# A change to a kernel

A Trainium2 kernel in Tile for eight cores. Each change is traced through the code before it is run; then its result is given, and at the end why.

## The inputs

The reference program's inputs, by name, type and shape, before any split over the cores:

~~~text
x: bfloat16 [2708, 256]
adj: bfloat16 [2708, 2708]
L0_gnn_gat_W: bfloat16 [3, 256, 256]
L0_gnn_gat_a: bfloat16 [3, 512, 1]
L0_gnn_edge_Wih: bfloat16 [768, 256]
L0_gnn_edge_Whh: bfloat16 [768, 256]
L0_gnn_edge_bih: bfloat16 [768]
L0_gnn_edge_bhh: bfloat16 [768]
L0_gnn_node_Wih: bfloat16 [768, 256]
L0_gnn_node_Whh: bfloat16 [768, 256]
L0_gnn_node_bih: bfloat16 [768]
L0_gnn_node_bhh: bfloat16 [768]
L1_gnn_W: bfloat16 [256, 256]
L1_gnn_a_src: bfloat16 [4, 64]
L1_gnn_a_dst: bfloat16 [4, 64]
L1_gnn_bias: bfloat16 [256]
~~~

## The kernel

This version passes the check below. Parts that the changes do not touch are left out, as marked.

~~~python
import numpy as np
import ml_dtypes
import concourse.bass as bass
from concourse import mybir
F32 = mybir.dt.float32
BF = mybir.dt.bfloat16
ALU = mybir.AluOpType
AF = mybir.ActivationFunctionType
AX = mybir.AxisListType
ET = mybir.EngineType
N, H = 2708, 256
R, S, SP, P = 8, 339, 352, 115
TO = (0, 112, 224)
TW = (112, 112, 115)
GROUPS = [list(range(8))]
START = [338 * r + r // 2 for r in range(R)]
TINY = 1e-37
CSH = 40.0
DELTA = 1e-30
BIG = 1e38
PC = 264
def input_shard_spec():
    return {}
def kdim(r, t):
    return 114 if (r % 2 == 0 and t == 2) else TW[t]
def ov(ap):
    (rs, _), inner = ap.ap[0], ap.ap[1]
    return bass.AP(ap.tensor, ap.offset, [[rs, P], [112 * rs, 3], list(inner)])
E_LO, E_HI, SMAX = -30.0, 110.0, 24.0
W_, ST_ = 116, 108
def safe_path(tc, ins, out):
    nc = tc.nc
    x, adj = ins["x"], ins["adj"]
    jts = [(j * 128, min(128, N - j * 128)) for j in range((N + 127) // 128)]
    NJ = len(jts)
    er_d = nc.dram_tensor("sf_er", [6, N], F32)
    ns_d = nc.dram_tensor("sf_ns", [N, 256], BF)
    x1_d = nc.dram_tensor("sf_x1", [N, 256], F32)
    h1_d = nc.dram_tensor("sf_h1", [N, 256], BF)
    ss_d = nc.dram_tensor("sf_ss", [4, N], F32)
    sd_d = nc.dram_tensor("sf_sd", [N, 4], F32)
    bf = ml_dtypes.bfloat16
    eye_d = nc.inline_tensor(np.eye(128, dtype=np.float32).astype(bf), name="sf_eye")
    nI_d = nc.inline_tensor((1 - np.eye(128)).astype(np.float32).astype(bf), name="sf_neye")
    def load_rows(dst, src2d):
        nf = N // 128
        nc.sync.dma_start(out=dst[:, 0:nf, :], in_=src2d[0:nf * 128, :].rearrange("(j p) c -> p j c", p=128))
        nc.sync.dma_start(out=dst[0:N - nf * 128, nf, :], in_=src2d[nf * 128:N, :])
    def layer_norm(sp, v, name):
        st = sp.tile([W_, 6], F32, name=name + "st")
        mv = sp.tile([W_, 2], F32, name=name + "mv")
        nc.vector.bn_stats(out=st[:], in_=v)
        nc.vector.bn_aggr(out=mv[:], in_=st[:])
        sd = sp.tile([W_, 1], F32, name=name + "sd")
        nc.vector.tensor_scalar(out=sd[:], in0=mv[:, 1:2], scalar1=1e-5, scalar2=None, op0=ALU.add)
        nc.scalar.activation(out=sd[:], in_=sd[:], func=AF.Sqrt)
        nc.vector.reciprocal(out=sd[:], in_=sd[:])
        nc.vector.tensor_scalar(out=v, in0=v, scalar1=mv[:, 0:1], scalar2=sd[:], op0=ALU.subtract, op1=ALU.mult)
    def transp(sp, pp, src, name):
        t = sp.tile([128, 2, W_], BF, name=name)
        for fb in range(2):
            p_ = pp.tile([128, 128], BF, tag="t", bufs=2, name="p_")
            nc.tensor.transpose(p_[:, 0:W_], src[:, fb * 128:(fb + 1) * 128], idb[0:W_, 0:W_])
            nc.vector.tensor_copy(out=t[:, fb, :], in_=p_[:, 0:W_])
        return t
    with tc.sbuf_pool(name="sf0", bufs=1) as s0:
        idb = s0.tile([128, 128], BF, name="idb")
        nc.sync.dma_start(out=idb[:], in_=eye_d[:, :])
        nid = s0.tile([128, 128], BF, name="nid")
        nc.sync.dma_start(out=nid[:], in_=nI_d[:, :])
        def masked_rows(sp, i0, de=None):
            a = sp.tile([W_, N], BF, name="a")
            nc.sync.dma_start(out=a[:], in_=adj[bass.ds(i0, W_), :])
            if de is not None:
                blk = sp.tile([W_, W_], F32, name="blk")
                nc.vector.tensor_tensor(out=blk[:], in0=a[:, bass.ds(i0, W_)], in1=idb[0:W_, 0:W_], op=ALU.mult)
                nc.vector.tensor_reduce(out=de, in_=blk[:], axis=AX.X, op=ALU.add)
            nc.vector.tensor_tensor(out=a[:, bass.ds(i0, W_)], in0=a[:, bass.ds(i0, W_)], in1=nid[0:W_, 0:W_], op=ALU.mult)
            return a
        with tc.sbuf_pool(name="sf1", bufs=1) as s1:
            hW = s1.tile([128, NJ, 768], BF, name="hW")
            with tc.sbuf_pool(name="sf2", bufs=1) as s2, tc.psum_pool(name="sfp", bufs=1) as pp:
                hA = s2.tile([128, NJ, 256], BF, name="hA")
                load_rows(hA, x)
                gW = s2.tile([128, 3, 2, 256], BF, name="gW")
                nc.sync.dma_start(out=gW[:].rearrange("p k b o -> p (k b) o"), in_=ins["L0_gnn_gat_W"].rearrange("k f o -> (k f) o").rearrange("(c p) o -> p c o", p=128))
                ga = s2.tile([128, 3, 512], BF, name="ga")
                nc.gpsimd.dma_start(out=ga[:], in_=ins["L0_gnn_gat_a"].rearrange("k o u -> k (o u)").partition_broadcast(128))
                U = s2.tile([128, NJ, 12], BF, name="U")
                with tc.For_i(0, NJ, 1) as j:
                    hj = s2.tile([128, 256], BF, name="hj")
                    nc.vector.tensor_copy(out=hj[:], in_=hA[:, bass.ds(j, 1), :].rearrange("p a c -> p (a c)"))
                    hjT = s2.tile([128, 2, 128], BF, name="hjT")
                    for fb in range(2):
                        p_ = pp.tile([128, 128], BF, tag="t", bufs=2, name="p_")
                        nc.tensor.transpose(p_[:], hj[:, fb * 128:(fb + 1) * 128], idb[:])
                        nc.vector.tensor_copy(out=hjT[:, fb, :], in_=p_[:])
                    uf = s2.tile([128, 6], F32, name="uf")
                    ub = s2.tile([128, 12], BF, name="ub")
                    w3 = s2.tile([128, 768], BF, name="w3")
                    for k in range(3):
                        q = pp.tile([128, 256], F32, tag="q", bufs=2, name="q")
                        for fb in range(2):
                            nc.tensor.matmul(q[:], hjT[:, fb, :], gW[:, k, fb, :], start=(fb == 0), stop=(fb == 1))
                        nc.vector.tensor_copy(out=w3[:, k * 256:(k + 1) * 256], in_=q[:])
                        for sgn in range(2):
                            tmp = s2.tile([128, 256], F32, name="tmp")
                            nc.vector.tensor_tensor(out=tmp[:], in0=q[:], in1=ga[:, k, sgn * 256:(sgn + 1) * 256], op=ALU.mult)
                            nc.vector.tensor_reduce(out=uf[:, sgn * 3 + k:sgn * 3 + k + 1], in_=tmp[:], axis=AX.X, op=ALU.add)
                    nc.vector.tensor_copy(out=ub[:, 0:6], in_=uf[:])
                    nc.vector.tensor_tensor(out=ub[:, 6:12], in0=uf[:], in1=ub[:, 0:6], op=ALU.subtract)
                    nc.vector.tensor_copy(out=hW[:, bass.ds(j, 1), :].rearrange("p a c -> p (a c)"), in_=w3[:])
                    nc.vector.tensor_copy(out=U[:, bass.ds(j, 1), :].rearrange("p a c -> p (a c)"), in_=ub[:])
                with tc.For_i(0, N - W_ + 1, ST_) as i0:
                    a = masked_rows(s2, i0)
                    e_ps = pp.tile([W_, 24], F32, name="e_ps")
                    n_ps = pp.tile([W_, 256], F32, name="n_ps")
                    for j, (j0, w) in enumerate(jts):
                        p_ = pp.tile([128, 128], BF, tag="t", bufs=2, name="p_")
                        nc.tensor.transpose(p_[0:w, 0:W_], a[:, j0:j0 + w], idb[0:W_, 0:W_])
                        at = s2.tile([128, 3, W_], BF, tag="at", bufs=2, name="at")
                        nc.vector.tensor_copy(out=at[0:w, 0, :], in_=p_[0:w, 0:W_])
                        nc.vector.tensor_scalar(out=at[0:w, 1, :], in0=at[0:w, 0, :], scalar1=0.0, scalar2=None, op0=ALU.is_gt)
                        nc.vector.tensor_scalar(out=at[0:w, 2, :], in0=at[0:w, 0, :], scalar1=0.0, scalar2=None, op0=ALU.is_lt)
                        for g in range(2):
                            nc.tensor.matmul(e_ps[:, g * 12:(g + 1) * 12], at[0:w, 1 + g, :], U[0:w, j, :], start=(j == 0 and g == 0), stop=(j == NJ - 1), skip_group_check=True)
                        nc.tensor.matmul(n_ps[:], at[0:w, 0, :], hA[0:w, j, :], start=(j == 0), stop=(j == NJ - 1))
                    es_ = s2.tile([W_, 24], F32, name="es_")
                    nc.vector.tensor_copy(out=es_[:], in_=e_ps[:])
                    ev = es_[:].rearrange("p (g l s k) -> p g l s k", g=2, l=2, s=2)
                    sm = s2.tile([W_, 2, 2, 3], F32, name="sm")
                    nc.vector.tensor_tensor(out=sm[:], in0=ev[:, :, 0, :, :], in1=ev[:, :, 1, :, :], op=ALU.add)
                    ee = s2.tile([W_, 2, 3], F32, name="ee")
                    nc.vector.tensor_tensor(out=ee[:, 0, :], in0=sm[:, 0, 0, :], in1=sm[:, 1, 1, :], op=ALU.add)
                    nc.vector.tensor_tensor(out=ee[:, 1, :], in0=sm[:, 1, 0, :], in1=sm[:, 0, 1, :], op=ALU.add)
                    el = s2.tile([W_, 2, 3], F32, name="el")
                    nc.vector.scalar_tensor_tensor(out=el[:], in0=ee[:], scalar=0.2, in1=ee[:], op0=ALU.mult, op1=ALU.max)
                    for c in range(6):
                        nc.sync.dma_start(out=er_d[c:c + 1, bass.ds(i0, W_)].rearrange("a p -> p a"), in_=el[:].rearrange("p g k -> p (g k)")[:, c:c + 1])
                    nsb = s2.tile([W_, 256], BF, name="nsb")
                    nc.vector.tensor_copy(out=nsb[:], in_=n_ps[:])
                    nc.sync.dma_start(out=ns_d[bass.ds(i0, W_), :], in_=nsb[:])
            with tc.sbuf_pool(name="sf3", bufs=1) as s3, tc.psum_pool(name="sfq", bufs=1) as pp:
                WT = {}
                for nm in ("edge_Wih", "edge_Whh", "node_Wih", "node_Whh"):
                    wn = s3.tile([128, 6, 256], BF, tag="wn", name="wn")
                    nc.sync.dma_start(out=wn[:], in_=ins["L0_gnn_" + nm].rearrange("(b p) f -> p b f", p=128))
                    wt = s3.tile([128, 2, 768], BF, name="w_" + nm)
                    for fb in range(2):
                        for ob in range(6):
                            p_ = pp.tile([128, 128], BF, tag="t", bufs=2, name="p_")
                            nc.tensor.transpose(p_[:], wn[:, ob, fb * 128:(fb + 1) * 128], idb[:])
                            nc.vector.tensor_copy(out=wt[:, fb, ob * 128:(ob + 1) * 128], in_=p_[:])
                    WT[nm] = wt
                bias = s3.tile([128, 4, 768], BF, name="bias")
                for i, nm in enumerate(("edge_bih", "edge_bhh", "node_bih", "node_bhh")):
                    nc.gpsimd.dma_start(out=bias[:, i, :], in_=ins["L0_gnn_" + nm][:].partition_broadcast(128))
                W1 = s3.tile([128, 2, 256], BF, name="W1")
                nc.sync.dma_start(out=W1[:], in_=ins["L1_gnn_W"].rearrange("(b p) o -> p b o", p=128))
                a1 = s3.tile([128, 2, 256], BF, name="a1")
                nc.gpsimd.dma_start(out=a1[:, 0, :], in_=ins["L1_gnn_a_src"].rearrange("h c -> (h c)").partition_broadcast(128))
                nc.gpsimd.dma_start(out=a1[:, 1, :], in_=ins["L1_gnn_a_dst"].rearrange("h c -> (h c)").partition_broadcast(128))
                with tc.For_i(0, N - W_ + 1, ST_) as i0:
                    de = s3.tile([W_, 1], F32, name="de")
                    a = masked_rows(s3, i0, de[:])
                    pos = s3.tile([W_, N], BF, name="pos")
                    neg = s3.tile([W_, N], BF, name="neg")
                    nc.vector.tensor_scalar(out=pos[:], in0=a[:], scalar1=0.0, scalar2=None, op0=ALU.is_gt)
                    nc.vector.tensor_scalar(out=neg[:], in0=a[:], scalar1=0.0, scalar2=None, op0=ALU.is_lt)
                    es = s3.tile([W_, 256], F32, name="es")
                    for k in range(3):
                        v = s3.tile([W_, N], F32, name="v")
                        er = s3.tile([W_, N], F32, name="er")
                        nc.gpsimd.dma_start(out=er[:], in_=er_d[k, :].partition_broadcast(W_))
                        nc.vector.tensor_tensor(out=v[:], in0=pos[:], in1=er[:], op=ALU.mult)
                        er2 = s3.tile([W_, N], F32, name="er2")
                        nc.gpsimd.dma_start(out=er2[:], in_=er_d[3 + k, :].partition_broadcast(W_))
                        nc.vector.tensor_tensor(out=er2[:], in0=neg[:], in1=er2[:], op=ALU.mult)
                        nc.vector.tensor_tensor(out=v[:], in0=v[:], in1=er2[:], op=ALU.add)
                        nc.vector.tensor_tensor(out=er2[:], in0=pos[:], in1=neg[:], op=ALU.add)
                        nc.vector.tensor_scalar(out=er2[:], in0=er2[:], scalar1=-1.0, scalar2=9e15, op0=ALU.add, op1=ALU.mult)
                        nc.vector.tensor_tensor(out=v[:], in0=v[:], in1=er2[:], op=ALU.add)
                        mx = s3.tile([W_, 1], F32, name="mx")
                        nc.vector.tensor_reduce(out=mx[:], in_=v[:], axis=AX.X, op=ALU.max)
                        nc.vector.tensor_scalar(out=mx[:], in0=mx[:], scalar1=-1.0, scalar2=None, op0=ALU.mult)
                        den = s3.tile([W_, 1], F32, name="den")
                        nc.scalar.activation(out=v[:], in_=v[:], func=AF.Exp, bias=mx[:], accum_out=den[:])
                        pa = s3.tile([W_, N], BF, name="pa")
                        nc.vector.tensor_tensor(out=pa[:], in0=v[:], in1=a[:], op=ALU.mult)
                        o_ps = pp.tile([W_, 256], F32, name="o_ps")
                        for j, (j0, w) in enumerate(jts):
                            p_ = pp.tile([128, 128], BF, tag="t", bufs=2, name="p_")
                            nc.tensor.transpose(p_[0:w, 0:W_], pa[:, j0:j0 + w], idb[0:W_, 0:W_])
                            pT = s3.tile([128, W_], BF, tag="pT", bufs=2, name="pT")
                            nc.vector.tensor_copy(out=pT[0:w, :], in_=p_[0:w, 0:W_])
                            nc.tensor.matmul(o_ps[:], pT[0:w, :], hW[0:w, j, k * 256:(k + 1) * 256], start=(j == 0), stop=(j == NJ - 1))
                        rd = s3.tile([W_, 1], F32, name="rd")
                        nc.vector.tensor_scalar(out=rd[:], in0=den[:], scalar1=3.0, scalar2=None, op0=ALU.mult)
                        nc.vector.reciprocal(out=rd[:], in_=rd[:])
                        if k == 0:
                            nc.vector.tensor_scalar(out=es[:], in0=o_ps[:], scalar1=rd[:], scalar2=None, op0=ALU.mult)
                        else:
                            nc.vector.scalar_tensor_tensor(out=es[:], in0=o_ps[:], scalar=rd[:], in1=es[:], op0=ALU.mult, op1=ALU.add)
                    hb = s3.tile([W_, 256], BF, name="hb")
                    nc.sync.dma_start(out=hb[:], in_=x[bass.ds(i0, W_), :])
                    nsb = s3.tile([W_, 256], BF, name="nsb")
                    nc.sync.dma_start(out=nsb[:], in_=ns_d[bass.ds(i0, W_), :])
                    esb = s3.tile([W_, 256], BF, name="esb")
                    nc.vector.tensor_copy(out=esb[:], in_=es[:])
                    hT = transp(s3, pp, hb, "hT")
                    y = s3.tile([W_, 256], F32, name="y")
                    nc.vector.tensor_copy(out=y[:], in_=hb[:])
                    for g, (src, gn) in enumerate(((nsb, "edge"), (esb, "node"))):
                        xT = transp(s3, pp, src, "xT")
                        gi = s3.tile([W_, 768], F32, name="gi")
                        gh = s3.tile([W_, 768], F32, name="gh")
                        for lT, wt, dst, bi in ((xT, WT[gn + "_Wih"], gi, 2 * g), (hT, WT[gn + "_Whh"], gh, 2 * g + 1)):
                            for c in range(3):
                                q = pp.tile([W_, 256], F32, tag="q", bufs=2, name="q")
# ... lines 220 to 222 left out
                        rz = s3.tile([W_, 512], F32, name="rz")
# ... lines 224 to 226 left out
                        n = s3.tile([W_, 256], F32, name="n")
# ... lines 228 to 230 left out
                        dlt = s3.tile([W_, 256], F32, name="dlt")
# ... lines 232 to 237 left out
                    yb = s3.tile([W_, 256], BF, name="yb")
                    nc.vector.tensor_copy(out=yb[:], in_=y[:])
                    yT = transp(s3, pp, yb, "yT")
                    q = pp.tile([W_, 256], F32, tag="q", bufs=2, name="q")
                    for fb in range(2):
                        nc.tensor.matmul(q[:], yT[:, fb, :], W1[:, fb, :], start=(fb == 0), stop=(fb == 1))
                    h1 = s3.tile([W_, 256], BF, name="h1")
                    nc.vector.tensor_copy(out=h1[:], in_=q[:])
                    nc.sync.dma_start(out=h1_d[bass.ds(i0, W_), :], in_=h1[:])
                    sv = s3.tile([W_, 2, 4], F32, name="sv")
                    for g in range(2):
                        tmp = s3.tile([W_, 4, 64], F32, name="tmp")
# ... lines 250 to 254 left out
        with tc.sbuf_pool(name="sf4", bufs=1) as s4, tc.psum_pool(name="sfr", bufs=1) as pp:
            h1 = s4.tile([128, NJ, 256], BF, name="h1")
            load_rows(h1, h1_d)
            srep = s4.tile([W_, 4, N], F32, name="srep")
            nc.gpsimd.dma_start(out=srep[:], in_=ss_d[:, :].partition_broadcast(W_))
            bs = s4.tile([W_, 256], BF, name="bs")
            nc.gpsimd.dma_start(out=bs[:], in_=ins["L1_gnn_bias"][:].partition_broadcast(W_))
            with tc.For_i(0, N - W_ + 1, ST_) as j0:
                ac = s4.tile([128, NJ, W_], BF, name="ac")
                load_rows(ac, adj[:, bass.ds(j0, W_)])
                mk = s4.tile([W_, N], BF, name="mk")
                for i, (i0, w) in enumerate(jts):
                    p_ = pp.tile([128, 128], BF, tag="t", bufs=2, name="p_")
                    nc.tensor.transpose(p_[0:W_, 0:w], ac[0:w, i, :], idb[0:w, 0:w])
                    nc.vector.tensor_scalar(out=mk[:, i0:i0 + w], in0=p_[0:W_, 0:w], scalar1=0.5, scalar2=None, op0=ALU.is_gt)
                dv = s4.tile([W_, 4], F32, name="dv")
                nc.sync.dma_start(out=dv[:], in_=sd_d[bass.ds(j0, W_), :])
                y = s4.tile([W_, 256], F32, name="y")
                nc.sync.dma_start(out=y[:], in_=x1_d[bass.ds(j0, W_), :])
                nc.vector.tensor_tensor(out=y[:], in0=y[:], in1=bs[:], op=ALU.add)
                for hd in range(4):
                    v = s4.tile([W_, N], F32, name="v")
# ... lines 277 to 279 left out
                    pn = s4.tile([W_, N], F32, name="pn")
                    nc.vector.tensor_scalar(out=pn[:], in0=mk[:], scalar1=-1.0, scalar2=1e9, op0=ALU.add, op1=ALU.mult)
                    nc.vector.tensor_tensor(out=v[:], in0=v[:], in1=pn[:], op=ALU.add)
                    mx = s4.tile([W_, 1], F32, name="mx")
                    nc.vector.tensor_reduce(out=mx[:], in_=v[:], axis=AX.X, op=ALU.max)
                    nc.vector.tensor_scalar(out=mx[:], in0=mx[:], scalar1=-1.0, scalar2=None, op0=ALU.mult)
                    den = s4.tile([W_, 1], F32, name="den")
                    nc.scalar.activation(out=v[:], in_=v[:], func=AF.Exp, bias=mx[:], accum_out=den[:])
                    pb = s4.tile([W_, N], BF, name="pb")
                    nc.vector.tensor_copy(out=pb[:], in_=v[:])
                    o_ps = pp.tile([W_, 64], F32, name="o_ps")
                    for i, (i0, w) in enumerate(jts):
                        p_ = pp.tile([128, 128], BF, tag="t", bufs=2, name="p_")
                        nc.tensor.transpose(p_[0:w, 0:W_], pb[:, i0:i0 + w], idb[0:W_, 0:W_])
                        pT = s4.tile([128, W_], BF, tag="pT", bufs=2, name="pT")
# ... lines 295 to 299 left out
                ob = s4.tile([W_, 256], BF, name="ob")
                nc.vector.tensor_copy(out=ob[:], in_=y[:])
                nc.sync.dma_start(out=out[bass.ds(j0, W_), :], in_=ob[:])
def kernel(tc, ins, outs):
# ... lines 304 to 317 left out
    def manual(*more):
        return tc.manual_schedule(engines={ET.PE, ET.DVE, ET.Activation} | set(more))
    ms = manual()
    with tc.sbuf_pool(name="sb", bufs=1) as sb:
        ident = sb.tile([128, 128], BF, name="ident")
        nc.sync.dma_start(out=ident[:], in_=eye_d[:, :])
        h_own = sb.tile([P, 3, H], BF, name="h_own")
        nc.sync.dma_start(out=h_own[:], in_=ov(x[bass.ds(start, S), :]))
        own = sb.tile([128, 8], F32, name="own")
        nc.gpsimd.dma_start(out=own[:], in_=own_d[bass.ds(pid, 1), :, :].rearrange("a p r -> (a p) r"))
        ga = sb.tile([128, 3, H], BF, name="ga")
        nc.gpsimd.dma_start(out=ga[:], in_=ins["L0_gnn_gat_a"].rearrange("k o u -> k (o u)")[:, 0:256].partition_broadcast(128))
        A = sb.tile([P, 3, R, S], BF, name="A", tag="A")
        hA = sb.tile([P, R, 3, H], BF, name="hA", tag="hA")
        gW = sb.tile([128, 3, 2, H], BF, name="gW")
        def load_A(r):
            nc.sync.dma_start(out=A[:, :, r, :], in_=ov(adj[bass.ds(start, S), START[r]:START[r] + S]))
        def load_h(r):
            nc.sync.dma_start(out=hA[:, r, :, :], in_=ov(x[START[r]:START[r] + S, :]))
        def load_gW():
            nc.sync.dma_start(out=gW[:].rearrange("p k b o -> p (k b) o"), in_=ins["L0_gnn_gat_W"].rearrange("k f o -> (k f) o").rearrange("(c p) o -> p c o", p=128))
# ... lines 339 to 341 left out
        Aown = sb.tile([P, 3, P], BF, name="Aown")
        for t in range(3):
            nc.gpsimd.dma_start(out=Aown[:, t, :], in_=adj[bass.ds(start + TO[t], P), bass.ds(start + TO[t], P)])
        Wn = {nm: sb.tile([128, 6, H], BF, name="n_" + nm, tag="n_" + nm) for nm in ("edge_Whh", "edge_Wih", "node_Whh", "node_Wih")}
        bcol = sb.tile([128, 4, 6], BF, name="bcol")
        for i, nm in enumerate(("edge_bih", "edge_bhh", "node_bih", "node_bhh")):
            nc.gpsimd.dma_start(out=bcol[:, i, :], in_=ins["L0_gnn_" + nm].rearrange("(b p) -> p b", p=128))
        W1 = sb.tile([128, 2, 256], BF, name="W1")
        nc.gpsimd.dma_start(out=W1[:], in_=ins["L1_gnn_W"].rearrange("(b p) o -> p b o", p=128))
        a1 = sb.tile([128, 2, 256], BF, name="a1")
        nc.gpsimd.dma_start(out=a1[:, 0, :], in_=ins["L1_gnn_a_src"].rearrange("h c -> (h c)").partition_broadcast(128))
        nc.gpsimd.dma_start(out=a1[:, 1, :], in_=ins["L1_gnn_a_dst"].rearrange("h c -> (h c)").partition_broadcast(128))
        sel = sb.tile([P + 1, 128], BF, name="sel")
        nc.gpsimd.dma_start(out=sel[:], in_=sel_d[:, :])
        b1 = sb.tile([128, 256], BF, name="b1")
        nc.gpsimd.dma_start(out=b1[:], in_=ins["L1_gnn_bias"][:].partition_broadcast(128))
        ones = sb.tile([128, 128], BF, name="ones")
        AT = sb.tile([P, R, 3, SP], BF, name="AT", tag="AT")
        PT = sb.tile([P, R, 3, SP], BF, name="PT", tag="PT")
        nc.gpsimd.memset(ones[:], 1.0)
        with tc.psum_pool(name="ps", bufs=2) as ps, ms:
            hT = sb.tile([128, 2, S + 1], BF, name="hT")
            Dm = sb.tile([P, R, P], BF, name="Dm")
            csh = sb.tile([128, 1], F32, name="csh")
            wz = sb.tile([128, 512], BF, name="wz")
            nc.vector.memset(wz[:], 1.0)
            def warm(n, tag="misc", bufs=1, cols=512):
                w_ps = ps.tile([128, 512], F32, tag=tag, bufs=bufs, name="w_ps")
                for _ in range(n):
                    nc.tensor.matmul(w_ps[:, 0:cols], wz[:, 0:128], wz[:, 0:cols], start=True, stop=True)
            warm(8)
            tp = ps.tile([128, 2, 512], BF, tag="tp")
# ... lines 374 to 383 left out
            def at_pe(r):
                tpa = ps.tile([P, 3, 340], BF, tag="tp", name="tpa")
                for tj in range(3):
                    for t in range(3):
                        nc.tensor.transpose(tpa[:, tj, TO[t]:TO[t] + TW[t]], A[0:TW[t], t, r, TO[tj]:TO[tj] + P], ident[0:TW[t], 0:TW[t]])
                if r in (3, 6):
                    nc.vector.tensor_copy(out=AT[:, r, :, 0:S], in_=tpa[:, :, 0:S])
                else:
                    nc.scalar.copy(out=AT[:, r, :, 0:S], in_=tpa[:, :, 0:S])
            def at_diag(r):
                v = AT[:, r, :, :]
                blk = bass.AP(v.tensor, v.offset, [list(v.ap[0]), [SP + 112, 3], [1, P]])
                nc.vector.tensor_tensor(out=blk, in0=blk, in1=Dm[:, r, :].unsqueeze(1).to_broadcast([P, 3, P]), op=ALU.mult)
            def at_mask(r):
                nc.vector.tensor_scalar(out=PT[:, r, :, 0:340], in0=AT[:, r, :, 0:340], scalar1=0.0, scalar2=None, op0=ALU.is_gt)
            ns_ps = [ps.tile([128, S], F32, tag="acc", name="ns_ps") for _ in range(2)]
            def ns_mm(r):
                for fb in range(2):
                    for tj in range(3):
                        K = kdim(r, tj)
                        nc.tensor.matmul(ns_ps[fb][:], hA[0:K, r, tj, fb * 128:(fb + 1) * 128], AT[0:K, r, tj, 0:S],
                                         start=(r == 0 and tj == 0), stop=(r == R - 1 and tj == 2))
            wa = sb.tile([128, 2, 3], F32, name="wa")
            wap = sb.tile([128, 256], F32, name="wap")
            wab = sb.tile([128, 2, 6], BF, name="wab")
            U = sb.tile([P, R, 18], BF, name="U")
            usend = sb.tile([P, 3, 6], BF, name="usend")
            ulo = sb.tile([P, 3, 3], F32, name="ulo")
            uf = sb.tile([P, 3, 3], F32, name="uf")
            dd = sb.tile([P, 3, P], BF, name="dd")
            deH = sb.tile([128, S + 1], BF, name="deH")
# ... lines 415 to 436 left out
            u_ps = ps.tile([P, 3, 6], F32, tag="misc", bufs=1)
# ... lines 438 to 452 left out
            ns_mm(2)
            with tc.collective(replica_groups=GROUPS, shared_outs=[U[:]], sems=1) as cc:
                (recv,) = cc.sems
                inc = cc.remote_dma_broadcast_einops(U[:], usend[:].rearrange("p t c -> p (t c)"), remote_sem=recv, repeat="R p f -> S p R f")
# ... lines 457 to 467 left out
            deB_ps = ps.tile([128, S], F32, tag="misc", bufs=1)
# ... lines 469 to 471 left out
            Wc = sb.tile([128, 2, 268], BF, name="Wc")
            cm_ps = ps.tile([128, 256], F32, tag="misc", bufs=1, name="cm_ps")
            avg = sb.tile([128, 128], BF, name="avg")
# ... lines 475 to 479 left out
            e_ps = ps.tile([128, 3, 6], F32, tag="gr", bufs=3)
            first = True
            for r in range(R):
                for tj in range(3):
                    K = kdim(r, tj)
# ... lines 485 to 490 left out
            elo = sb.tile([P, 3, 3], F32, name="elo")
            nc.vector.tensor_copy(out=elo[:], in_=e_ps[0:P, :, 3:6])
            ef = sb.tile([P, 3, 3], F32, name="ef")
            nc.vector.tensor_tensor(out=ef[:], in0=e_ps[0:P, :, 0:3], in1=elo[:], op=ALU.add)
            esend = sb.tile([P, 9], F32, name="esend")
            nc.vector.scalar_tensor_tensor(out=esend[:].rearrange("p (t c) -> p t c", t=3), in0=ef[:], scalar=0.2, in1=ef[:], op0=ALU.mult, op1=ALU.max)
            E = sb.tile([P, R, 9], F32, name="E")
            with tc.collective(replica_groups=GROUPS, shared_outs=[E[:]], sems=1) as cc:
                (recv,) = cc.sems
                inc = cc.remote_dma_broadcast_einops(E[:], esend[:], remote_sem=recv, repeat="R p f -> S p R f")
                cc.wait_inc(recv, inc, acquire=[E[:]])
            pf = sb.tile([P, R, 9], F32, name="pf")
            nc.scalar.activation(out=pf[:], in_=E[:], func=AF.Exp, bias=csh[0:P, :])
            pb = sb.tile([P, R, 9], BF, name="pb")
            nc.vector.tensor_copy(out=pb[:], in_=pf[:])
            hps_ = {}
            def mk_hp(k, r0, r1, eng=nc.vector):
                if k not in hps_:
                    hps_[k] = sb.tile([P, R, 3, 256], BF, tag=("hpA", "hpB", "hpA")[k], name="hp%d" % k)
                for r in range(r0, r1):
                    for tj in range(3):
                        eng.tensor_scalar(out=hps_[k][:, r, tj, :], in0=hA[:, r, tj, :], scalar1=pf[:, r, tj * 3 + k:tj * 3 + k + 1], scalar2=None, op0=ALU.mult)
            mk_hp(0, 6, R, nc.gpsimd)
            mk_hp(0, 0, 2)
            good = sb.tile([P, 41], F32, name="good")
            gtmp = sb.tile([P, 2, 24], F32, name="gtmp")
            mn = sb.tile([P, R], F32, name="mn")
# ... lines 518 to 520 left out
            nsT = sb.tile([128, 2, S + 1], BF, name="nsT")
            nc.scalar.copy(out=nsT[:, 0, 0:S], in_=ns_ps[0][:])
            nc.vector.tensor_copy(out=nsT[:, 1, 0:S], in_=ns_ps[1][:])
            bh = sb.tile([128, 2, 4], F32, name="bh")
            bnh = sb.tile([128, 2, 2], F32, name="bnh")
            bni = sb.tile([128, 2, 2], F32, name="bni")
# ... lines 527 to 531 left out
            WT = {}
            def mk_wt(nm, eng, tag="gr", nb=3):
                wt = sb.tile([128, 2, 768], BF, name="t_" + nm, tag="t_" + nm)
                for fb in range(2):
                    tpw = ps.tile([128, 768], BF, tag=tag, bufs=nb, name="tpw")
                    for ob in range(6):
                        nc.tensor.transpose(tpw[:, ob * 128:(ob + 1) * 128], Wn[nm][:, ob, fb * 128:(fb + 1) * 128], ident[:])
                    if eng[fb]:
                        nc.vector.tensor_copy(out=wt[:, fb, :], in_=tpw[:])
                    else:
                        nc.scalar.copy(out=wt[:, fb, :], in_=tpw[:])
                WT[nm] = wt
            def hn_half(g):
                nm = ("edge_Whh", "node_Whh")[g]
                hnh = sb.tile([128, 2, S + 1], BF, name="hnh%d" % g)
                for fb in range(2):
                    a = ps.tile([128, S], F32, tag="tp", name="a")
                    for kb in range(2):
                        nc.tensor.matmul(a[:], WT[nm][:, kb, 512 + fb * 128:512 + (fb + 1) * 128], hT[:, kb, 0:S], start=(kb == 0), stop=(kb == 1))
                    nc.scalar.activation(out=hnh[:, fb, 0:S], in_=a[:], func=AF.Identity, scale=0.5, bias=bnh[:, g, fb:fb + 1])
                return hnh
            class Gru:
                def __init__(self, g, hnh, base2, out, pre_tags, inn_tag):
                    self.g, self.hnh, self.base2, self.out = g, hnh, base2, out
                    self.Wi, self.Wh = WT[("edge_Wih", "node_Wih")[g]], WT[("edge_Whh", "node_Whh")[g]]
                    self.th = sb.tile([128, 4, S + 1], BF, tag="th", name="th")
                    self.pt, self.it = pre_tags, inn_tag
                    self.blk, self.inn_ps, self.n, self.al, self.be = {}, {}, {}, {}, {}
                def pre(self, ob):
                    tag, nb = self.pt[ob]
                    a = ps.tile([128, S], F32, tag=tag, bufs=nb, name="a")
                    for kb in range(2):
                        nc.tensor.matmul(a[:], self.Wh[:, kb, ob * 128:(ob + 1) * 128], hT[:, kb, 0:S], start=(kb == 0), stop=False)
                    self.blk[ob] = a
                def fin(self, ob, xT):
                    a = self.blk[ob]
                    for kb in range(2):
                        nc.tensor.matmul(a[:], self.Wi[:, kb, ob * 128:(ob + 1) * 128], xT[kb], start=False, stop=(kb == 1))
                    nc.scalar.activation(out=self.th[:, ob, 0:S], in_=a[:], func=AF.Tanh, scale=0.5, bias=bh[:, self.g, ob:ob + 1])
                def inn(self, fb, xT):
                    a = ps.tile([128, S], F32, tag=self.it, name="inn")
                    nc.tensor.matmul(a[:], ident[:], self.hnh[:, fb, 0:S], start=True, stop=False)
                    for kb in range(2):
                        nc.tensor.matmul(a[:], self.Wi[:, kb, 512 + fb * 128:512 + (fb + 1) * 128], xT[kb], start=False, stop=False)
                    self.inn_ps[fb] = a
                def tt(self, fb):
                    q = sb.tile([128, S + 1], BF, tag="q", bufs=2, name="q")
                    nc.vector.tensor_tensor(out=q[:, 0:S], in0=self.th[:, fb, 0:S], in1=self.hnh[:, fb, 0:S], op=ALU.mult)
                    self.n[fb] = q
                def tn(self, fb):
                    nc.tensor.matmul(self.inn_ps[fb][:], ident[:], self.n[fb][:, 0:S], start=False, stop=True)
                    n = sb.tile([128, S + 1], BF, tag="n", bufs=2, name="n")
                    nc.scalar.activation(out=n[:, 0:S], in_=self.inn_ps[fb][:], func=AF.Tanh, bias=bni[:, self.g, fb:fb + 1])
                    self.n[fb] = n
                def zparts(self, fb):
                    z = self.th[:, 2 + fb, 0:S]
                    b_ = sb.tile([128, S + 1], BF, tag="be", bufs=2, name="be")
                    nc.vector.tensor_tensor(out=b_[:, 0:S], in0=z, in1=deH[:, 0:S], op=ALU.mult)
                    a_ = sb.tile([128, S + 1], BF, tag="al", bufs=2, name="al")
                    nc.vector.tensor_tensor(out=a_[:, 0:S], in0=z, in1=gg[:, fb, 0:S], op=ALU.mult)
                    nc.vector.tensor_tensor(out=b_[:, 0:S], in0=deH[:, 0:S], in1=b_[:, 0:S], op=ALU.subtract)
                    nc.vector.tensor_tensor(out=a_[:, 0:S], in0=a_[:, 0:S], in1=self.base2[:, fb, 0:S], op=ALU.add)
                    self.al[fb], self.be[fb] = a_, b_
                def nparts(self, fb):
                    m = sb.tile([128, S + 1], BF, tag="m", bufs=2, name="m")
                    nc.vector.tensor_tensor(out=m[:, 0:S], in0=self.n[fb][:, 0:S], in1=self.be[fb][:, 0:S], op=ALU.mult)
                    self.n[fb] = m
                def zz(self, fb):
                    z = self.th[:, 2 + fb, 0:S]
                    b_ = sb.tile([128, S + 1], BF, tag="be", bufs=2, name="be")
                    nc.vector.tensor_tensor(out=b_[:, 0:S], in0=z, in1=deH[:, 0:S], op=ALU.mult)
                    a_ = sb.tile([128, S + 1], BF, tag="al", bufs=2, name="al")
                    nc.vector.tensor_tensor(out=a_[:, 0:S], in0=z, in1=gg[:, fb, 0:S], op=ALU.mult)
                    nc.vector.tensor_tensor(out=b_[:, 0:S], in0=deH[:, 0:S], in1=b_[:, 0:S], op=ALU.subtract)
                    nc.vector.tensor_tensor(out=a_[:, 0:S], in0=a_[:, 0:S], in1=self.base2[:, fb, 0:S], op=ALU.add)
                    self.al[fb], self.be[fb] = a_, b_
                def yy(self, fb):
                    m = sb.tile([128, S + 1], BF, tag="m", bufs=2, name="m")
                    nc.vector.tensor_tensor(out=m[:, 0:S], in0=self.n[fb][:, 0:S], in1=self.be[fb][:, 0:S], op=ALU.mult)
                    nc.vector.tensor_tensor(out=self.out[:, fb, 0:S], in0=m[:, 0:S], in1=self.al[fb][:, 0:S], op=ALU.add)
            dg = sb.tile([P, 3, 3, P], BF, name="dg", tag="OUTX")
            rB = sb.tile([128, 3, S + 1], F32, name="rB")
            def mk_dg(k):
                nc.vector.tensor_tensor(out=dg[:, k, :, :], in0=ident[0:P, 0:P].unsqueeze(1).to_broadcast([P, 3, P]),
                                        in1=rden[:, :, k:k + 1].to_broadcast([P, 3, P]), op=ALU.mult)
            def mk_rB(k):
                a = ps.tile([128, S], F32, tag="gr", bufs=3, name="a")
                for t in range(3):
                    nc.tensor.matmul(a[:, TO[t]:TO[t] + TW[t]], ones[0:TW[t], :], dg[0:TW[t], k, t, 0:TW[t]], start=True, stop=True, skip_group_check=True)
                nc.scalar.copy(out=rB[:, k, 0:S], in_=a[:])
            ZT = {}
            def z_mm(k, fb, r0=0, r1=R):
                if r0 == 0:
                    ZT[k, fb] = ps.tile([128, S], F32, tag="acc", name="z_ps")
                for r in range(r0, r1):
                    for tj in range(3):
                        K = kdim(r, tj)
                        nc.tensor.matmul(ZT[k, fb][:], hps_[k][0:K, r, tj, fb * 128:(fb + 1) * 128], AT[0:K, r, tj, 0:S],
                                         start=(r == 0 and tj == 0), stop=(r == R - 1 and tj == 2))
            def z_ev(k, fb):
                z = sb.tile([128, S + 1], BF, tag="ZT", bufs=4, name="ZT")
                nc.vector.tensor_tensor(out=z[:, 0:S], in0=ZT[k, fb][:], in1=rB[:, k, 0:S], op=ALU.mult)
                ZT[k, fb] = z
            es_ps = []
            def es_mm(k, fb):
                if not es_ps:
                    es_ps.extend(ps.tile([128, S], F32, tag="gr", bufs=3, name="es_ps") for _ in range(2))
                for ob in range(2):
                    nc.tensor.matmul(es_ps[ob][:], gW[:, k, fb, ob * 128:(ob + 1) * 128], ZT[k, fb][:, 0:S],
                                     start=(k == 0 and fb == 0), stop=(k == 2 and fb == 1))
            mk_wt("edge_Whh", (0, 1))
            mk_wt("edge_Wih", (0, 1))
            gg = sb.tile([128, 2, S + 1], BF, name="gg")
            nc.vector.tensor_tensor(out=gg[:, :, 0:S], in0=hT[:, :, 0:S], in1=deH[:, 0:S].unsqueeze(1).to_broadcast([128, 2, S]), op=ALU.mult)
            hg = sb.tile([128, 2, S + 1], BF, name="hg")
            nc.vector.scalar_tensor_tensor(out=hg[:, :, 0:S], in0=gg[:, :, 0:S], scalar=2.0, in1=hT[:, :, 0:S], op0=ALU.mult, op1=ALU.add)
            hnh0 = hn_half(0)
            base2 = sb.tile([128, 2, S + 1], BF, name="base2")
# ... lines 650 to 660 left out
            Ac = sb.tile([P, R, 3, SP], BF, name="Ac", tag="A")
# ... lines 662 to 672 left out
            den_ps = ps.tile([128, 3, 3], F32, tag="misc", bufs=1)
            first = True
            for r in range(R):
                for tj in range(3):
                    K = kdim(r, tj)
# ... lines 678 to 687 left out
            ws = sb.tile([128, 2, 8], F32, name="ws")
            rden = sb.tile([P, 3, 3], F32, name="rden")
# ... lines 690 to 717 left out
            junk = sb.tile([P, 3, SP], BF, name="junk")
# ... lines 719 to 730 left out
            nm_ = sb.tile([P + 1, R, 3, SP], BF, name="nm_", tag="hpB")
            nc.vector.memset(Ac[:, :, :, S:SP], 0.0)
            def masks(r0, r1):
                for r in range(r0, r1):
                    nc.vector.tensor_scalar(out=nm_[0:P, r, :, 0:340], in0=Ac[:, r, :, 0:340], scalar1=0.5, scalar2=-BIG, op0=ALU.is_le, op1=ALU.mult)
                    nc.vector.tensor_scalar(out=Ac[:, r, :, 0:340], in0=Ac[:, r, :, 0:340], scalar1=0.5, scalar2=None, op0=ALU.is_gt)
# ... lines 737 to 748 left out
            esT = sb.tile([128, 2, S + 1], BF, name="esT")
# ... lines 750 to 763 left out
            def y_part(src, fb, first=False, last=False):
                if first:
                    hps.extend(ps.tile([P, 268], F32, tag="gr", bufs=3, name="hps") for _ in range(3))
                    yns.extend(ps.tile([P, 256], F32, tag=("tp", "tp", "misc")[t], bufs=(2, 2, 1)[t], name="yn%d" % t) for t in range(3))
                for t in range(3):
                    w = src[:, TO[t]:TO[t] + P]
                    nc.tensor.matmul(yns[t][:, fb * 128:(fb + 1) * 128], w, ident[:], start=first, stop=last, skip_group_check=True)
                    nc.tensor.matmul(hps[t][:], w, Wc[:, fb, :], start=first, stop=last)
# ... lines 772 to 779 left out
            mhalf = sb.tile([P, 1], F32, name="mhalf")
            nc.gpsimd.memset(mhalf[:], -0.5)
            class LnStats:
                def __init__(self, srcs):
                    self.srcs = srcs
                    self.sts = [sb.tile([P, 6], F32, tag="st", bufs=3, name="st") for _ in srcs]
                    self.mvs = [sb.tile([P, 2], F32, tag="mv", bufs=3, name="mv") for _ in srcs]
                    self.rss = [sb.tile([P, 1], F32, tag="rs", bufs=3, name="rs") for _ in srcs]
                    self.ves = [sb.tile([P, 1], F32, tag="ve", bufs=3, name="ve") for _ in srcs]
                def stage(self, i, k):
                    if k == 0:
                        nc.vector.bn_stats(out=self.sts[i][:], in_=self.srcs[i])
                    elif k == 1:
                        nc.vector.bn_aggr(out=self.mvs[i][:], in_=self.sts[i][:])
                    else:
                        nc.vector.tensor_scalar(out=self.ves[i][:], in0=self.mvs[i][:, 1:2], scalar1=1e-5, scalar2=None, op0=ALU.add)
                        nc.gpsimd.tensor_tensor(out=self.rss[i][:], in0=self.ves[i][:], in1=mhalf[:], op=ALU.pow)
# ... lines 797 to 800 left out
            ynS = sb.tile([P, 3, 256], F32, name="ynS")
# ... lines 802 to 804 left out
            csend = sb.tile([128, 5], F32, name="csend")
            flag = sb.tile([1, 1], mybir.dt.int32, name="flag")
            nc.gpsimd.memset(csend[:], 0.0)
            pay = [sb.tile([P, 4, 66], BF, name="pay%d" % t) for t in range(3)]
            HP = [sb.tile([P, R, PC], BF, name="HP%d" % t, tag=("n_edge_Wih", "n_edge_Whh", "n_node_Wih")[t]) for t in range(3)]
            ind = sb.tile([P, 2, 2], BF, name="ind")
# ... lines 811 to 814 left out
            CS = sb.tile([128, R, 5], F32, name="CS")
            cst = sb.tile([128, 2], F32, name="cst")
            cst2 = sb.tile([128, 2], F32, name="cst2")
            mrep = sb.tile([128, 2, 128], BF, name="mrep")
            b4b = sb.tile([P, 3, 2], BF, name="b4b")
            b4x = sb.tile([P, 3, 2], F32, name="b4x")
            b4 = sb.tile([P, 3, 2], F32, name="b4")
            x1b = sb.tile([P, 3, 256], BF, name="x1b")
            dgb = sb.tile([P, 3, 4, P], BF, name="dgb", tag="hpA")
            Bt_ps = [ps.tile([128, S], F32, tag=("acc", "acc", "misc", "gr")[hd], bufs=(2, 2, 1, 3)[hd], name="Bt_ps") for hd in range(4)]
            with tc.collective(replica_groups=GROUPS, shared_outs=[h_[:] for h_ in HP], sems=3) as cc:
# ... lines 826 to 846 left out
                Bn = sb.tile([P, 2, 340], BF, name="Bn")
                Bt = sb.tile([P, 2, 340], BF, name="Bt")
# ... lines 849 to 857 left out
            xb = sb.tile([P, 3, 256], F32, name="xb")
        NW = 4
        wd = [sb.tile([P, 2, SP], BF, name="wd%d" % i) for i in range(NW)]
        wx = [sb.tile([P, 2, SP], BF, name="wx%d" % i) for i in range(NW)]
# ... lines 862 to 864 left out
        W1z = sb.tile([128, 2, 260], BF, name="W1z")
# ... lines 866 to 868 left out
        with tc.psum_pool(name="ps2", bufs=1, reuse_waits="tile") as ps2, manual(ET.Pool):
            o_ps = [ps2.tile([128, 392], F32, name="o%d" % t) for t in range(3)]
            ks = [(r, tj) for tj in range(3) for r in range(R)]
            Q = [sb.tile([P, R // 2, 3, 2, 340], BF, name="Q%d" % i, tag=("AT", "PT")[i]) for i in range(2)]
            NB = 2
            xq = {}
            def qv(idx):
                r, tj = ks[idx]
                return Q[r // 4][:, r % 4, tj, :, 0:S]
            def mk_q(idx, nh, eng):
                r, tj = ks[idx]
                eng.tensor_tensor(out=qv(idx)[:, 0:nh, :], in0=nm_[0:P, r, tj, 0:S].unsqueeze(1).to_broadcast([P, nh, S]), in1=Bn[:, 0:nh, 0:S], op=ALU.add)
            def build_x(idx):
                r, tj = ks[idx]
                xp = ps2.tile([128, S], F32, tag="xp", bufs=3, name="xp")
                nc.tensor.matmul(xp[:], sel[:], nm_[:, r, tj, 0:S], start=True, stop=True)
                xq[idx] = xp
            def d_max(idx):
                r, tj = ks[idx]
                hpv = HP[tj][:, r, :].rearrange("p (h c) -> p h c", h=4)
                for hd in range(2):
                    nc.vector.tensor_scalar(out=wd[idx % NW][:, hd, 0:340], in0=Bt[:, hd, :], scalar1=hpv[:, 2 + hd, 65:66], scalar2=None, op0=ALU.max)
            for idx in range(NB, len(ks)):
                if idx not in (3,):
                    mk_q(idx, 1, nc.gpsimd)
                if idx == 5:
                    gv = sb.tile([P, 24], F32, name="gv")
                    nc.gpsimd.tensor_copy(out=gv[:, 0:6], in_=b4b[:].rearrange("p t h -> p (t h)"))
                    nc.gpsimd.tensor_copy(out=gv[:, 6:12], in_=b4x[:].rearrange("p t h -> p (t h)"))
                    for t in range(3):
                        nc.gpsimd.tensor_copy(out=gv[:, 12 + t * 4:16 + t * 4], in_=pay[t][:, :, 65])
                    nc.gpsimd.tensor_scalar(out=gtmp[:, 0, :], in0=gv[:], scalar1=float(np.exp(-SMAX)), scalar2=None, op0=ALU.is_ge)
                    nc.gpsimd.tensor_scalar(out=gtmp[:, 1, :], in0=gv[:], scalar1=float(np.exp(SMAX)), scalar2=None, op0=ALU.is_le)
                    nc.gpsimd.tensor_tensor(out=good[:, 17:41], in0=gtmp[:, 0, :], in1=gtmp[:, 1, :], op=ALU.mult)
                if idx in (6, 7, 8):
                    mv, rs = mvs[idx - 6]
                    nc.gpsimd.tensor_scalar(out=x1b[:, idx - 6, :], in0=ynS[:, idx - 6, :], scalar1=mv[:, 0:1], scalar2=rs[:], op0=ALU.subtract, op1=ALU.mult)
            for t in range(3):
                nc.gpsimd.tensor_tensor(out=xb[:, t, :], in0=x1b[:, t, :], in1=b1[0:P, :], op=ALU.add)
            mk_q(0, 2, nc.vector)
            d_max(0)
            mk_q(1, 2, nc.vector)
            mk_q(3, 1, nc.vector)
            for idx, (r, tj) in enumerate(ks):
                K = kdim(r, tj)
                d, xw = wd[idx % NW], wx[idx % NW]
                hpv = HP[tj][:, r, :].rearrange("p (h c) -> p h c", h=4)
                if idx + 1 < len(ks):
                    d_max(idx + 1)
                for hd in (0, 1):
                    if hd == 1 and idx >= NB:
                        nc.scalar.activation(out=xw[:, hd, 0:S], in_=xq[idx][0:P, :], func=AF.Relu, bias=hpv[:, hd, 65:66])
                    else:
                        nc.scalar.activation(out=xw[:, hd, 0:S], in_=qv(idx)[:, hd, :], func=AF.Relu, bias=hpv[:, hd, 65:66])
                nc.vector.tensor_tensor(out=d[:, :, 0:340], in0=d[:, :, 0:340], in1=Ac[:, r, tj, 0:340].unsqueeze(1).to_broadcast([P, 2, 340]), op=ALU.mult)
                if NB <= idx + 2 < len(ks):
                    build_x(idx + 2)
                for t in range(3):
                    c = slice(TO[t], TO[t] + 128)
                    nc.tensor.matmul(o_ps[t][:, 260:391], Ac[0:K, r, tj, c], HP[tj][0:K, r, 0:131], start=(idx == 0), stop=False, skip_group_check=True)
                if idx == 11:
                    cs_ps = ps2.tile([128, 2, 2], F32, name="cs_ps")
                    for fb in range(2):
                        for t in range(3):
                            nc.tensor.matmul(cs_ps[:, fb, :], x1b[0:TW[t], t, fb * 128:(fb + 1) * 128], ind[0:TW[t], t // 2, :], start=(fb == 0 and t == 0), stop=(t == 2), skip_group_check=True)
                if idx == 12:
                    with tc.collective(replica_groups=GROUPS, shared_outs=[CS[:]], sems=1) as cc:
                        nc.vector.tensor_copy(out=csend[:, 0:4], in_=cs_ps[:].rearrange("p b u -> p (b u)"))
                        nc.vector.tensor_reduce(out=csend[0:P, 4:5], in_=good[:], axis=AX.X, op=ALU.add)
                        inc = cc.remote_dma_broadcast_einops(CS[:], csend[:], remote_sem=cc.sems[0], repeat="R p f -> S p R f")
                        cc.wait_inc(cc.sems[0], inc, acquire=[CS[:]])
                if idx == 17:
                    nc.vector.tensor_reduce(out=cst[:], in_=CS[:, :, 0:4].rearrange("p r (b u) -> p b r u", b=2)[:, :, :, 0], axis=AX.X, op=ALU.add)
                    nc.vector.tensor_reduce(out=cst2[:], in_=CS[:, :, 0:4].rearrange("p (q o) (b u) -> p b q o u", b=2, o=2)[:, :, :, 1, 1], axis=AX.X, op=ALU.add)
                if idx == 16:
                    gs = sb.tile([128, 1], F32, name="gs")
                    nc.vector.tensor_reduce(out=gs[:], in_=CS[:, :, 4], axis=AX.X, op=ALU.add)
                if idx == 17:
                    gsb = sb.tile([128, 1], BF, name="gsb")
                    nc.vector.tensor_scalar(out=gsb[:], in0=gs[:], scalar1=-1.0, scalar2=41.0 * R, op0=ALU.mult, op1=ALU.add)
                    fl_ps = ps2.tile([128, 1], F32, name="fl_ps")
                    nc.tensor.matmul(fl_ps[:], ones[0:P, :], gsb[0:P, :], start=True, stop=True)
                if idx == 19:
                    nc.vector.tensor_scalar(out=flag[:], in0=fl_ps[0:1, :], scalar1=0.5, scalar2=None, op0=ALU.is_gt)
                if idx == 18:
                    nc.vector.tensor_tensor(out=cst[:], in0=cst[:], in1=cst2[:], op=ALU.add)
                    nc.vector.tensor_copy(out=b4[:], in_=b4b[:])
                if idx == 19:
                    nc.vector.tensor_scalar(out=cst[:], in0=cst[:], scalar1=DELTA / N, scalar2=None, op0=ALU.mult)
                if idx == 20:
                    nc.vector.tensor_copy(out=mrep[:], in_=cst[:].unsqueeze(2).to_broadcast([128, 2, 128]))
                if idx == 21:
                    for t in range(3):
                        for fb in range(2):
                            nc.tensor.matmul(o_ps[t][:, 0:260], mrep[:, fb, :], W1z[:, fb, :], start=False, stop=False, skip_group_check=True)
                last = idx == len(ks) - 1
                for t in range(3):
                    c = slice(TO[t], TO[t] + 128)
                    for hd in range(2):
                        nc.tensor.matmul(o_ps[t][:, 130 + hd * 65:195 + hd * 65], d[0:K, hd, c], hpv[0:K, 2 + hd, 0:65], start=False, stop=last, skip_group_check=True)
                    for hd in range(2):
                        nc.tensor.matmul(o_ps[t][:, hd * 65:hd * 65 + 65], xw[0:K, hd, c], hpv[0:K, hd, 0:65], start=False, stop=last, skip_group_check=True)
            x2 = [sb.tile([P, 256], BF, name="x2_%d" % t) for t in range(3)]
            OUT = [sb.tile([P, R, 256], BF, name="OUT%d" % t, tag=("t_edge_Wih", "t_edge_Whh", "t_node_Wih")[t]) for t in range(3)]
            y2 = sb.tile([P, 3, 256], F32, name="y2")
            os_ = sb.tile([P, 3, 4, 65], F32, name="os_")
            with tc.collective(replica_groups=GROUPS, shared_outs=[o_[:] for o_ in OUT], sems=3) as cc:
                for t in range(3):
                    for hd in range(2):
                        nc.scalar.mul(out=os_[:, t, hd, :], in_=o_ps[t][0:P, 260 + hd * 66:325 + hd * 66], mul=b4[:, t, hd:hd + 1])
                    nc.scalar.copy(out=os_[:, t, 2:4, :], in_=o_ps[t][0:P, 130:260].rearrange("p (h c) -> p h c", h=2))
                rds = [sb.tile([P, 4], F32, tag="rd", bufs=3, name="rd") for _ in range(3)]
                lnt = LnStats([y2[:, t, :] for t in range(3)])
                incs = []
                def fin2(t, k):
                    yv = y2[:, t, :].rearrange("p (h c) -> p h c", h=4)
                    if k == 0:
                        nc.vector.tensor_tensor(out=os_[:, t, 0:2, :], in0=os_[:, t, 0:2, :], in1=o_ps[t][0:P, 0:130].rearrange("p (h c) -> p h c", h=2), op=ALU.add)
                    elif k == 1:
                        nc.vector.tensor_scalar(out=rds[t][:].unsqueeze(2), in0=os_[:, t, :, 64:65], scalar1=DELTA, scalar2=None, op0=ALU.add)
                    elif k == 2:
                        nc.vector.reciprocal(out=rds[t][:], in_=rds[t][:])
                    elif k == 3:
                        nc.vector.tensor_tensor(out=yv, in0=os_[:, t, :, 0:64], in1=rds[t][:].unsqueeze(2).to_broadcast([P, 4, 64]), op=ALU.mult)
                    elif k == 4:
                        nc.vector.tensor_tensor(out=y2[:, t, :], in0=y2[:, t, :], in1=xb[:, t, :], op=ALU.add)
                    elif k < 8:
                        lnt.stage(t, k - 5)
                    else:
                        mv, rs = lnt.mvs[t], lnt.rss[t]
                        nc.vector.tensor_scalar(out=x2[t][:], in0=y2[:, t, :], scalar1=mv[:, 0:1], scalar2=rs[:], op0=ALU.subtract, op1=ALU.mult)
                        incs.append(cc.remote_dma_broadcast_einops(OUT[t][:], x2[t][:], remote_sem=cc.sems[t], repeat="R p f -> S p R f"))
                for tk in "00 01 10 02 11 03 12 04 13 05 20 06 21 07 14 22 08 15 23 16 24 17 25 18 26 27 28".split():
                    fin2(int(tk[0]), int(tk[1]))
                for t in range(3):
                    cc.wait_inc(cc.sems[t], incs[t], acquire=[OUT[t][:]])
            for t in range(3):
                for b in range(2):
                    K = kdim(b, t)
                    o0 = START[b] + TO[t]
                    dst = out[o0:o0 + K, :]
                    dst = bass.AP(dst.tensor, dst.offset, [[256, K], [677 * 256, 4], [1, 256]])
                    nc.sync.dma_start(out=dst, in_=OUT[t][0:K, :, :].rearrange("p (q b) f -> p q b f", b=2)[:, :, b, :])
        fv = nc.values_load(flag[0:1, 0:1], min_val=0, max_val=1)
    with tc.If(fv > 0):
        safe_path(tc, ins, out)
~~~

## The check

Each version is built for the chip and then run in the instruction-level simulator with its race detector on. The run must end, and the outputs must be finite and agree with the reference within bounds. A version can fail by a data race, a semaphore race, a deadlock, NaN or inf, wrong values, a read of memory that it has not written, or a refusal by the build. The simulator fills memory that was never written with NaN and refuses most reads of bytes that still belong to an earlier tile. Tile gives a tile its slot at its first write; tiles of one tag take their slots in the order in which the code first writes them, while other ready work may be reordered; a deadlock over slots is found when the kernel is built.

## Change 1, to the kernel above

~~~diff
--- before.py
+++ after.py
@@ -81,6 +81,7 @@
             hW = s1.tile([128, NJ, 768], BF, name="hW")
             with tc.sbuf_pool(name="sf2", bufs=1) as s2, tc.psum_pool(name="sfp", bufs=1) as pp:
                 hA = s2.tile([128, NJ, 256], BF, name="hA")
+                nc.vector.memset(hA[:], 0.0)
                 load_rows(hA, x)
                 gW = s2.tile([128, 3, 2, 256], BF, name="gW")
                 nc.sync.dma_start(out=gW[:].rearrange("p k b o -> p (k b) o"), in_=ins["L0_gnn_gat_W"].rearrange("k f o -> (k f) o").rearrange("(c p) o -> p c o", p=128))
@@ -1010,5 +1011,5 @@
                     dst = bass.AP(dst.tensor, dst.offset, [[256, K], [677 * 256, 4], [1, 256]])
                     nc.sync.dma_start(out=dst, in_=OUT[t][0:K, :, :].rearrange("p (q b) f -> p q b f", b=2)[:, :, b, :])
         fv = nc.values_load(flag[0:1, 0:1], min_val=0, max_val=1)
-    with tc.If(fv > 0):
+    with tc.If(fv < 1):
         safe_path(tc, ins, out)
~~~

### Trace

1. The diff, hunk by hunk.
   - Hunk 1: in `safe_path`, `nc.vector.memset(hA[:], 0.0)` comes before `load_rows(hA, x)`. It touches `hA`, BF [128, NJ, 256], one slot of pool `sf2`. No shape, tag or PSUM bank changes.
   - Hunk 2: `tc.If(fv > 0)` becomes `tc.If(fv < 1)`. With `flag` 0 the body of `safe_path` now runs after the fast path, and it writes `out` again.

2. What does the memset cover? N = 2708 and `nf = N // 128` = 21, so NJ = 22 and the tail is 2708 - 2688 = 20 rows. `load_rows` fills columns 0..20 on 128 partitions and column 21 on partitions 0..19. The projection loop copies `hA[:, bass.ds(j, 1), :]` on all 128 partitions. At j = 0 and j = 10 the bytes come from the DMA. At j = 21, partitions 20..127 would never have been written, and NaN through `nc.tensor.transpose` would spread into every output. The memset writes exactly those bytes.

3. Is the memset ordered with the loads? Vector writes and sync DMA writes overlap in one tile. Tile tracks WAW on that tile and makes the DMAs wait, so rows 0..19 of column 21 end as x. A BF zero memset into SBUF is legal on VectorE, and no space is added.

4. Which way does the branch go? `flag` is written by `op0=ALU.is_gt` against 0.5 on 41·R minus the sum of good counts. With healthy data that gives 0, so `fv < 1` holds on every core, since CS is broadcast to all. The range 0..1 makes `< 1` the exact complement of `> 0`. The fallback is therefore the result judged.

5. Do the dynamic loops stay in bounds? `For_i(0, 2593, 108)` gives i0 = 0, 108, …, 2592, which is 25 trips. A middle trip, 1296, covers 1296..1411. The last covers 2592..2707, exactly N. Neighbouring trips rewrite 8 rows of `ns_d` or `out` with equal values. The default back edge drains and places barriers between trips, so the rewrites are ordered.

6. Are other partial tiles read beyond what was written? In the second loop, `p_[0:w, 0:W_]`, `at[0:w, ...]`, `U[0:w, j, :]` and `hA[0:w, j, :]` all use w = 20 at j = 21. In the GAT loop, `pT[0:w, :]` and `hW[0:w, j, ...]` do the same. In the last stage `ac[0:w, i, :]` is cut to 20 rows. `h1` there is also loaded only to row 20 of column 21; its reading matmul is in lines 295 to 299, left out. `transp` fills all 128 partitions of 116 columns.

7. Is accumulation sound in `e_ps`? Both 12-column groups share a bank. Only j = 0, g = 0 has start; it clears the bank's bits, and g = 1 then overwrites its disjoint columns. That is the first idiom the Trainium skill gives on the PSUM page for two groups sharing a bank. `n_ps` has its own bank. Pool `sfp` holds t×2, q×2, e_ps and n_ps, six of eight banks. Transposed widths 116, 128 and 20 are even, so the pairwise 2-byte writes land in place.

8. Do the numbers stay finite? Masked entries get -9e15 before the row maximum is subtracted, so Exp gives 0, and `den` is at least 1 because the maximum contributes exp(0). A row with no neighbours gets all ones, and `pa` is zero there through `a`. In the last stage -1e9 works the same way. Logits keep a high and a low BF half through `ub`, so accuracy should hold.

9. Does the new write of `out` race with the fast path's, or reuse of `sb` bytes with remote arrivals? The fast path's `nc.sync.dma_start(out=dst, ...)` and the fallback's store are both Tile-tracked accesses to `out`. Incoming broadcasts into `OUT` are met by `cc.wait_inc(cc.sems[t], incs[t], acquire=[OUT[t][:]])` before the pool closes. Local completion of sends from `x2` rests on the collective helper, which is not printed.

10. Are the DRAM scratches ordered? `er_d` and `ns_d` are written in one loop and read in a later one, with drains and barriers at back edges, and Tile follows accesses. The writes of `x1_d`, `ss_d` and `sd_d` lie in omitted lines.

11. No printed line yields a fault. The riskiest new access is the full-partition read of `hA` at j = 21, closed by the added memset; what remains is the omitted code, chiefly 295 to 299, and the longer run. The forecast is a pass through the fallback.

Verdict before the run: it passes the check (chance of passing: 71 in 100).

### Result

The version passed the check.

## Why change 1 passed

A near version read memory that it had not written, or went out of bounds:

~~~text
concourse.bass_interp.WorkerFailure: Worker process crashed during simulation: 1 (exit code 1), 2 (exit code 1), 3 (exit code 1), 4 (exit code 1), 5 (exit code 1), 6 (exit code 1), 7 (exit code 1), 8 (exit code 1)
Worker 1 raised RuntimeError: Attempt to read data for sbuf tensor hA_2014 (id: 177) accessed memory that's potentially conflicting with
- n_node_Whh_140 (line 345, id: 16)
(The other workers' errors are in this exception's `raised`, and on stderr.)
~~~

From that version to this one:

~~~diff
--- before.py
+++ after.py
@@ -82,4 +82,5 @@
             with tc.sbuf_pool(name="sf2", bufs=1) as s2, tc.psum_pool(name="sfp", bufs=1) as pp:
                 hA = s2.tile([128, NJ, 256], BF, name="hA")
+                nc.vector.memset(hA[:], 0.0)
                 load_rows(hA, x)
                 gW = s2.tile([128, 3, 2, 256], BF, name="gW")
~~~

The riskiest read is the projection loop's `nc.vector.tensor_copy(out=hj[:], in_=hA[:, bass.ds(j, 1), :].rearrange("p a c -> p (a c)"))`. It takes all 128 partitions at every j, while `load_rows` fills block 21 only on `dst[0:N - nf * 128, nf, :]`: 2708 - 21·128 = 20 partitions. Partitions 20 to 127 of that block belong to no load.

`nc.vector.memset(hA[:], 0.0)` writes the whole tile first, and the loads then replace the valid rows, so the padding reads as zero.

The near version lacks only that line. Its message names a read of `hA_2014` whose bytes may still belong to `n_node_Whh_140`, an earlier tile of the fast path; the reading instruction is not named, but the printed code leaves only this copy, since the one other read of this `hA`, in the `n_ps` matmul, is cut to `0:w`. The rule, a refused read of bytes that still belong to an earlier tile, comes from the check and the message.

With `fv < 1` a zero `flag` takes the fallback. That the failing version crashed on a `safe_path` tile shows the arm did run on worker 1; all eight workers crashed, but the errors of the other seven are not printed.

On a chip. No chip run of this version is shown, and a pass in the simulator leaves that open.

The trace in hindsight. The forecast was right. Step 2 decided it: 22 blocks, 20 tail rows and a full-partition copy, closed by the memset.

Step 2's "NaN through `nc.tensor.transpose` would spread into every output" misses the actual failure: the near run stopped at a refused read of an earlier tile's bytes, so whether NaN would have spread through the full-partition transpose was never tested. Step 2's "The memset writes exactly those bytes" is also false: it writes the whole tile, and the loads then replace the valid rows.

Step 9's claim that incoming broadcasts are met by `cc.wait_inc` before the pool closes is loose: that call only declares the coming count and holds no engine. It is the later output DMAs, which read the acquired `OUT` tiles, that wait for it.

The result settles the doubts of steps 9 to 11 for the simulator: sends from `x2`, the scratch tensors and the omitted `h1` matmul. Those, and part of step 6, rested on left-out lines or on the collective helper, which is not printed.

To carry over. When a change makes a rarely taken path run, compare each full-partition read of a tile whose last block is loaded partially with what was written there, and look for a fill ordered before the loads.
